# A change to a kernel

A Trainium2 kernel in raw Bass for eight cores. Each change is traced through the code before it is run; then its result is given, and at the end why.

## The inputs

From the reference program:

~~~python
kernel_name = 'mk_seq_preln_d1_jaxref_2048_707b64'
~~~

The reference program's inputs, by name, type and shape, before any split over the cores:

~~~text
L0_attn_x: float32 [4, 2048, 2048]
L0_attn_Wq: float32 [2048, 2048]
L0_attn_Wk: float32 [2048, 2048]
L0_attn_Wv: float32 [2048, 2048]
L0_attn_Wo: float32 [2048, 2048]
L0_attn_rms_w: float32 [2048]
L0_ffn_W1: float32 [8192, 2048]
L0_ffn_W2: float32 [2048, 8192]
L0_ffn_W3: float32 [8192, 2048]
~~~

## The kernel

This version passes the check below. Parts that the changes do not touch are left out, as marked.

~~~python
import itertools
import math
from contextlib import ExitStack
import numpy as np
import concourse.bass as bass
import concourse.mybir as mybir
from concourse.bass_utils import run_bass_kernel_spmd
F32 = mybir.dt.float32
BF16 = mybir.dt.bfloat16
AF = mybir.ActivationFunctionType
ALU = mybir.AluOpType
D = 2048
NH = 16
T = 1024
NTC = 8
C = 128
EPS = 1e-5
W2SCALE = 1.0 / math.sqrt(8192.0)
def _slopes():
    start = 2.0 ** (-(2.0 ** (-(math.log2(NH) - 3))))
    s = np.array([start * start ** i for i in range(NH)], dtype=np.float64)
    return np.exp(-s)
def _popcount_parity(a):
    v = a.copy()
    out = np.zeros_like(v)
# ... lines 26 to 29 left out
def rotary_tables(t0):
    freq = (1.0 / 1024.0) ** np.linspace(0.0, 1.0, 32)
    theta = np.arange(t0, t0 + T, dtype=np.float64)[:, None] * freq[None, :]
    theta = theta.reshape(NTC, C, 32).transpose(1, 0, 2).reshape(C, NTC * 32)
    return np.cos(theta).astype(np.float32), np.sin(theta).astype(np.float32)
def host_constants(core_id):
    import ml_dtypes
    r = _slopes()
    cosm, sinm = rotary_tables((core_id % 2) * T)
    cosp, sinp = rotary_tables((1 - core_id % 2) * T)
    idx = np.arange(C, dtype=np.float64)
    diff = idx[None, :] - idx[:, None]
    dmask = np.zeros((4, C, 4 * C))
    qdec = np.zeros((4, C, 4 * C))
    kd = np.zeros((C, NH))
    r128 = np.zeros((C, NH))
    for h in range(NH):
        g, cols = h // 4, slice(h % 4 * C, (h % 4 + 1) * C)
        dmask[g, :, cols] = np.where(diff >= 0, r[h] ** np.maximum(diff, 0.0), 0.0)
        qdec[g, :, cols] = (r[h] ** (idx + 1.0))[None, :]
        kd[:, h] = r[h] ** (C - 1.0 - idx)
# ... lines 51 to 61 stand in the diff
    nk, nm = K // 128, M // 128
    t = W.reshape(nk, 128, nm, 128).transpose(2, 1, 0, 3)
    return np.ascontiguousarray(t.reshape(nm, 128, nk * 128))
def tile_rhs(W):
    return np.ascontiguousarray(W.reshape(16, 128, 4, 512).transpose(2, 1, 0, 3).reshape(4, 128, 16 * 512))
def bitrev5(x):
    r = 0
    for b in range(5):
# ... lines 70 to 86 left out
def butterfly_plan():
# ... lines 88 to 92 left out
    for mi, m in enumerate(MORDER):
        level[m] = 0
        new = True
        while new:
            new = False
            for lv, bit in enumerate(LEVELS):
# ... lines 99 to 120 left out
def out_tiles():
    order = []
    for mblk in range(4):
# ... lines 124 to 132 left out
    for mblk in range(4):
        for i, (d, p) in enumerate(order[mblk]):
# ... lines 135 to 137 left out
def ahead(g, p, kind):
    if g == 0 and p < 3:
        return p + 3 * kind
    return 40 * g + 2 * p + kind
def own(g, m, kind):
    return 40 * g + 16 + 3 * m + kind
def outward(t, n):
    return 160 + 4 * t + n
# ... lines 146 to 158 left out
def turn_ahead(g, p):
    return 24 * g + p
def turn_own(g, m, q):
    return 24 * g + 8 + 2 * m + q
def build_program():
    nc = bass.Bass("TRN2", target_bir_lowering=False)
    s = Sems(nc)
    x_h = nc.dram_tensor("x", [T, D], F32, kind="ExternalInput")
    xa_h = nc.dram_tensor("xa", [T, D], F32, kind="ExternalInput")
    wq_h = nc.dram_tensor("wq_t", [4, 128, 8192], F32, kind="ExternalInput")
    wk_h = nc.dram_tensor("wk_t", [4, 128, 8192], F32, kind="ExternalInput")
    wv_h = nc.dram_tensor("wv_t", [4, 128, 8192], F32, kind="ExternalInput")
    wo_h = nc.dram_tensor("wo_t", [4, 128, 8192], F32, kind="ExternalInput")
# ... lines 172 to 188 stand in the diff
        with ExitStack() as st:
            if at:
                st.enter_context(nc.sbuf_tensor(f"under_{name}", [128, at // 2], BF16))
            return st.enter_context(nc.sbuf_tensor(name, [128, cols], dtype))
    def bank(name, cols, dtype, at):
        with ExitStack() as st:
            if at:
                st.enter_context(nc.psum_tensor(f"under_{name}", [128, at * 512], F32))
            return st.enter_context(nc.psum_tensor(name, [128, cols], dtype))
    xln = place("xln", 16 * T, BF16, 0)
    OT = place("OT", 16 * T, BF16, 32768)
    xlna = place("xlna", 16 * T, BF16, 65536)
    slotC, slotD, slotA, slotB = [place(f"slot{n}", 8192, BF16, 98304 + 16384 * i) for i, n in enumerate("CDAB")]
    slotE = place("slotE", 8192, BF16, 167936)
    WK, WV, WQ = (slotA, slotD, slotB, slotE), (slotB, slotE, slotC, slotA), (slotC, slotA, slotD, slotB)
# ... lines 204 to 210 stand in the diff
    qtok = place("qtok", 512, BF16, 190464)
    rotc = [place(f"rotc{i}", 256, F32, 191488 + 2048 * i) for i in range(2)]
    rots = [place(f"rots{i}", 256, F32, 192512 + 2048 * i) for i in range(2)]
    qkT = place("qkT", 1024, BF16, 195584)
    qdT = place("qdT", 512, BF16, 197632)
    stil = place("stil", 512, BF16, 198656)
    state = place("state", 512, F32, 199680)
    state_bf = place("state_bf", 512, BF16, 201728)
# ... lines 219 to 228 stand in the diff
    mv = [place(f"mv{i}", 2, F32, 210880 + 32 * i) for i in range(2)]
    lg = [place(f"lg{i}", 1, F32, 210944 + 32 * i) for i in range(2)]
    rstd = [place(f"rstd{i}", 1, F32, 211008 + 32 * i) for i in range(2)]
    omom = place("omom", 24 * NTC, F32, 211072)
    omv = place("omv", 2 * NTC, F32, 211840)
    oms = place("oms", NTC, F32, 211904)
    olg = place("olg", NTC, F32, 211936)
    orstd = place("orstd", NTC, F32, 211968)
    xs = [place(f"xs{i}", D, F32, at) for i, at in enumerate((167936, 131072, 139264, 147456))]
    xn2 = [place(f"xn2_{i}", D, BF16, 155648 + 4096 * i) for i in range(2)]
    hid = place("hid", 66 * T, BF16, 32768)
    wb1 = [place(f"wb1_{i}", 2048, BF16, at) for i, at in enumerate((176128, 167936))]
    wb3 = [place(f"wb3_{i}", 2048, BF16, at) for i, at in enumerate((180224, 172032))]
    gsil = [place(f"gsil{i}", T, BF16, 184320 + 2048 * i) for i in range(2)]
    htmp = [place(f"htmp{i}", T, BF16, 188416 + 2048 * i) for i in range(2)]
    w2land = [place(f"w2land{i}", 1024, F32, 192512 + 4096 * i) for i in range(4)]
    w2ring = [wb[i][:, 1024 * j: 1024 * (j + 1)] for wb, i in ((wb1, 0), (wb3, 0), (wb1, 1), (wb3, 1)) for j in range(2)]
    xpb = [t[:, :].bitcast(F32) for t in (gsil[0], gsil[1], htmp[0], htmp[1])]
# ... lines 247 to 257 stand in the diff
            return xln[:, (p - W2_RING) * 512:(p - W2_RING + 1) * 512]
        return w2ring[p % W2_RING][:, d * 512:(d + 1) * 512]
    HALF = [slice(0, 512), slice(512, 1024)]
    HEAD = [slice(h * 128, (h + 1) * 128) for h in range(4)]
    def quarter(n):
        return slice(n * 512, (n + 1) * 512)
    def col(k, half):
        return slice(k * T + half * 512, k * T + (half + 1) * 512)
    def row(k):
        return slice(k * T, (k + 1) * T)
    def of_chunk(k, tc):
        return slice(k * T + tc * 128, k * T + (tc + 1) * 128)
# ... lines 270 to 276 left out
    def sync_program(e):
        def load_x(n):
            if n >= 2:
                e.wait_ge(s("ln1_normed"), n - 1)
            src = xa_h if n < 8 else x_h
            e.dma_start(out=xland[n % 2][:, :], in_=src.ap()[n % 8 * 128:(n % 8 + 1) * 128, :]
                        ).then_inc(s(f"x_landed{n % 2}"), 16)
        def load_tables(g):
            if g:
                e.wait_ge(s("masked"), 8 * g)
                e.wait_ge(s("q_decayed"), 8 * g)
                e.wait_ge(s("o_copied"), 8 * g)
# ... lines 289 to 300 stand in the diff
                e.wait_ge(s("scored"), i)
                e.wait_ge(s("q_decayed"), i)
            e.wait_ge(s("rotated"), turn_own(g, m, 0) + 1)
            e.wait_ge(s("proj_act"), SCALAR_READ[own(g, m, 0)])
            e.dma_start_transpose(out=qkT[:, 512:1024].rearrange("p (h t) -> p h t", h=4), in_=ktok[m % 2][:, :]
                                  ).then_inc(s("qk_placed"), 16)
            e.wait_ge(s("rotated"), turn_own(g, m, 1) + 1)
            e.wait_ge(s("proj_act"), SCALAR_READ[own(g, m, 2)])
            e.dma_start_transpose(out=qkT[:, 0:512].rearrange("p (h t) -> p h t", h=4), in_=qtok[:, :]
                                  ).then_inc(s("qk_placed"), 16)
        def turn_o(i):
            e.wait_ge(s("o_copied"), i + 1)
            at = i * 512
            e.dma_start_transpose(out=OT[:, at:at + 512].rearrange("p (h t) -> p h t", h=4), in_=otok[:, :]
# ... lines 315 to 347 stand in the diff
            elif gi >= 4:
                e.wait_ge(s("w2_combined"), gi - 3)
            e.dma_start(out=w2land[gi % 4][:, :], in_=w2_h.ap()[gi // 32, gi % 32]).then_inc(s(f"w2_landed{gi % 4}"), 16)
        for i in range(8):
            e.wait_ge(s(f"out_stored{i}"), 16 * 4)
    def gpsimd_program(e):
        def load_piece(src, block, c, dst, name):
            cut = slice(c * 2048, (c + 1) * 2048)
            e.dma_start(out=dst[:, cut], in_=src.ap()[block][:, cut]).then_inc(s(name), 16)
        def load_next(g, x):
            if g == 0 and 1 <= x <= 4:
                load_piece(wq_h, 0, x - 1, WQ[0], "wq_landed")
            if g and x < 4:
                if x == 0:
                    e.wait_ge(s("proj_mm"), own(g - 1, 7, 0) + 1)
                load_piece(wq_h, g, x, WQ[g], "wq_landed")
            first = 5 if g == 0 else 4
            if x == first and g:
                e.wait_ge(s("proj_mm"), own(g - 1, 7, 2) + 1)
# ... lines 367 to 374 left out
            if g == 3 and x == 8:
                e.wait_ge(s("proj_mm"), ahead(3, 7, 1) + 1)
# ... lines 377 to 380 left out
        def rotate(n, j, dst):
# ... lines 382 to 385 left out
            o = dst[:, :].rearrange("p (h s d) -> p h s d", h=4, s=2)
            e.tensor_add(o[:, :, 0, 0:32], c[:, :, 0, :], r[:, :, 1, :])
            e.tensor_sub(o[:, :, 1, 0:32], c[:, :, 1, :], r[:, :, 0, :]).then_inc(s("rotated"), 1)
        def carry(g, u):
            e.wait_ge(s("state_updated"), 15 * g + u + 1)
            if u >= 7:
                i = 8 * g + u - 7
                if i:
                    e.wait_ge(s("o_mm"), i)
                e.tensor_copy(state_bf[:, :], state[:, :]).then_inc(s("state_cast"), 1)
            if u < 14:
# ... lines 397 to 407 stand in the diff
                if p == 0 and g:
                    carry(g - 1, 14)
                load_next(g, p)
                if p >= 2:
                    e.wait_ge(s("state_mm"), 15 * g + p - 1)
                elif g and p == 1:
                    e.wait_ge(s("qk_placed"), 32 * 8 * g)
                elif g:
                    e.wait_ge(s("state_mm"), 15 * g)
                    e.wait_ge(s("qk_placed"), 32 * (8 * g - 1))
                rotate(turn_ahead(g, p), ahead(g, p, 0), ktok[p % 2])
# ... lines 419 to 421 left out
                elif p and (g or p > 2):
                    carry(g, p - 1)
            for m in range(8):
# ... lines 425 to 429 left out
                    e.wait_ge(s("qk_placed"), 32 * (8 * g + m - 1))
                rotate(turn_own(g, m, 0), own(g, m, 0), ktok[m % 2])
                if m == 0:
                    carry(g, 7)
                if 8 * g + m:
                    e.wait_ge(s("qk_placed"), 32 * (8 * g + m))
                rotate(turn_own(g, m, 1), own(g, m, 2), qtok)
# ... lines 437 to 443 stand in the diff
            else:
                e.wait_ge(s("gate_mm"), mi - 1)
            e.dma_start(out=wb1[mi % 2][:, :], in_=w1_h.ap()[MORDER[mi]]).then_inc(s(f"w1_landed{mi % 2}"), 16)
            if mi >= 2:
                e.wait_ge(s("lin_mm"), mi - 1)
            e.dma_start(out=wb3[mi % 2][:, :], in_=w3_h.ap()[MORDER[mi]]).then_inc(s(f"w3_landed{mi % 2}"), 16)
    def tensor_program(e):
        def project(j, lhs, rhs):
            if j >= 3:
                e.wait_ge(s("proj_vec"), VECTOR_READ[j - 3])
                e.wait_ge(s("proj_act"), SCALAR_READ[j - 3])
# ... lines 455 to 469 stand in the diff
                e.wait_ge(s("masked"), i)
            for h in range(4):
                mm = e.matmul(pS[:, HEAD[h]], qkT[:, (4 + h) * 128:(5 + h) * 128], qkT[:, HEAD[h]], start=True, stop=True)
            mm.then_inc(s("scored"), 1)
        def attend(i):
            g, m = i // 8, i % 8
            e.wait_ge(s("masked"), i + 1)
# ... lines 477 to 480 left out
            for h in range(4):
                e.matmul(pO[:, HEAD[h]], stil[:, HEAD[h]], vtok[m % 2][:, HEAD[h]], start=True, stop=False)
                mm = e.matmul(pO[:, HEAD[h]], qdT[:, HEAD[h]], state_bf[:, HEAD[h]], start=False, stop=True)
            mm.then_inc(s("o_mm"), 1)
        def add_to_state(g, u):
            if u < 8:
                e.wait_ge(s("rotated"), turn_ahead(g, u) + 1)
                e.wait_ge(s("proj_act"), SCALAR_READ[ahead(g, u, 0)])
                e.wait_ge(s("proj_vec"), VECTOR_READ[ahead(g, u, 1)])
            else:
                e.wait_ge(s("v_decayed"), 7 * g + u - 7)
                e.wait_ge(s("rotated"), turn_own(g, u - 8, 0) + 1)
                e.wait_ge(s("proj_act"), SCALAR_READ[own(g, u - 8, 0)])
            if 15 * g + u:
                e.wait_ge(s("state_updated"), 15 * g + u)
# ... lines 496 to 518 stand in the diff
                if g and p == 1:
# ... lines 520 to 527 stand in the diff
                if g and p == 0:
                    score(8 * g - 1)
# ... lines 530 to 542 stand in the diff
                if m >= 1:
                    attend(i - 1)
                    add_to_state(g, 8 + m - 1)
        for t in range(8):
            for n in range(4):
                if t == 0:
                    e.wait_ge(s(f"wo_landed{n}"), 64)
                if n == 0:
                    e.wait_ge(s("o_placed"), 16 * (24 + t + 1))
                project(outward(t, n), lambda h: OT[:, o_cell(h, t)], WO[n])
                if t == 0 and n == 1:
# ... lines 554 to 559 stand in the diff
                              xln[:, col(k, half)], start=(k == 0), stop=(k == 15))
            return mm
        def lin(mi, half):
            for k in range(16):
# ... lines 564 to 578 stand in the diff
            e.wait_ge(s("gated"), mi + 1)
            e.matmul(pg[mi % 2][:, HALF[0]], H128s[:, :], htmp[mi % 2][:, HALF[0]], start=True, stop=True)
            e.matmul(pg[mi % 2][:, HALF[1]], H128s[:, :], htmp[mi % 2][:, HALF[1]], start=True,
                     stop=True).then_inc(s("had_mm"), 1)
        for mi in range(1, 64):
            par = mi % 2
            e.wait_ge(s(f"w1_landed{par}"), 16 * (mi // 2 + 1))
            if mi >= 2:
                e.wait_ge(s("hid_evac"), mi - 1)
            else:
                e.wait_ge(s("proj_vec"), VECTOR_READ[outward(7, 3)])
            for k in range(16):
                for half in range(2):
                    mm = e.matmul(pg[par][:, HALF[half]], wb1[par][:, k * 128:(k + 1) * 128],
                                  xln[:, col(k, half)], start=(k == 0), stop=(k == 15))
            mm.then_inc(s("gate_mm"), 1)
            hadamard(mi - 1)
# ... lines 596 to 598 left out
            for k in range(16):
                for half in range(2):
                    mm = e.matmul(pl[par][:, HALF[half]], wb3[par][:, k * 128:(k + 1) * 128],
                                  xln[:, col(k, half)], start=(k == 0), stop=(k == 15))
            mm.then_inc(s("lin_mm"), 1)
        def out_mm(mblk, at, tc):
            d, p = OUT_TILES[mblk][at]
            hs = SLOT_OF[2 * p + d] * T + tc * 128
            return e.matmul(p8[tc][:, :], hid[:, hs:hs + 128], w2_tile(mblk, d, p), start=(at == 0), stop=(at == 63))
        def tile_ready(mblk, at):
            d, p = OUT_TILES[mblk][at]
            e.wait_ge(s("w2_combined"), 32 * mblk + p + 1)
            if mblk == 0:
                e.wait_ge(s("butterflies"), ENDED_BY[2 * p + d])
# ... lines 613 to 626 stand in the diff
                for at in range(4):
                    mm = out_mm(mblk, at, tc)
                    if tc == (3 if mblk == 0 else 7):
                        mm.then_inc(s("out_tiles"), 1)
            for at in range(4, 60):
                tile_ready(mblk, at)
                for tc in range(8):
# ... lines 634 to 637 left out
            for tc in range(8):
                for at in range(60, 64):
# ... lines 640 to 642 left out
                    elif at == 63:
                        mm.then_inc(s("out_banks"), 1)
    def scalar_program(e):
        def root(tag, n):
            e.wait_ge(s(f"{tag}_aggr"), n + 1)
            if n >= 2:
                e.wait_ge(s(f"{tag}_normed"), n - 1)
# ... lines 650 to 660 stand in the diff
        def copy_v(j, i):
            e.wait_ge(s("proj_mm"), j + 1)
            if i >= 2:
                e.wait_ge(s("o_mm"), i - 1)
            e.activation(out=vtok[i % 2][:, :], in_=pP[j % 3][:, :], func=AF.Copy).then_inc(s("proj_act"), 1)
# ... lines 666 to 702 stand in the diff
                    e.wait_ge(s("state_mm"), 15 * g + p - 1)
                elif g and p == 1:
                    e.wait_ge(s("qk_placed"), 32 * 8 * g)
                elif g:
# ... lines 707 to 718 stand in the diff
                pass_part(own(g, m, 0), ktok[m % 2])
# ... lines 720 to 743 stand in the diff
                         scale=W2SCALE).then_inc(s("hid_evac"), 1)
        for mi in range(64):
            par = mi % 2
            e.wait_ge(s("gate_mm"), mi + 1)
            if mi >= 2:
                e.wait_ge(s("gated"), mi - 1)
            e.activation(out=gsil[par][:, :], in_=pg[par][:, :], func=AF.Silu).then_inc(s("silu"), 1)
# ... lines 751 to 759 left out
        for mblk in range(4):
# ... lines 761 to 765 left out
                e.wait_ge(s("out_added"), mblk * 8 + tc + 1)
                e.dma_start(out=out_h.ap()[tc * 128:(tc + 1) * 128, quarter(mblk)], in_=xpb[tc]).then_inc(s(f"out_stored{tc}"), 16)
    def vector_program(e):
        def measure(tag, n, src, part):
            return e.bn_stats(mom[n % 2][:, 6 * part:6 * part + 6], src[:, quarter(part)])
        def gather_moments(tag, n):
            e.wait_ge(s(f"{tag}_measured"), n + 1)
# ... lines 773 to 784 stand in the diff
            e.wait_ge(s(f"x_landed{n % 2}"), 16 * (n // 2 + 1))
            for part in range(3):
                measure("ln1", n, xland[n % 2], part)
            measure("ln1", n, xland[n % 2], 3).then_inc(s("ln1_measured"), 1)
            gather_moments("ln1", n)
        def norm_x(n):
            norm("ln1", n, xn[n % 2], xland[n % 2])
        def rotary_products(n, j, cos, sin, tc):
            e.wait_ge(s("proj_mm"), j + 1)
            if n >= 2:
                e.wait_ge(s("rotated"), n - 1)
            src = rotated_part(pP[j % 3])
            for dst, tab in ((rotc[n % 2], cos), (rots[n % 2], sin)):
                mul = e.tensor_mul(dst[:, :].rearrange("p (x d) -> p x d", d=32), src,
                                   tab[:, tc * 32:(tc + 1) * 32].unsqueeze(1).broadcast_to([128, 8, 32]))
            mul.then_inc(s("proj_vec"), 1)
        def decay_v(g, x, src):
            return e.tensor_mul(vdec[x % 2][:, :].rearrange("p (h d) -> p h d", h=4), src[:, :].rearrange("p (h d) -> p h d", h=4),
                                kds[:, 4 * g:4 * g + 4].unsqueeze(2).broadcast_to([128, 4, 128]))
        def decay_v_ahead(g, p):
            j = ahead(g, p, 1)
            e.wait_ge(s("proj_mm"), j + 1)
            if p >= 2:
                e.wait_ge(s("state_mm"), 15 * g + p - 1)
            elif g:
                e.wait_ge(s("state_mm"), 15 * g)
            decay_v(g, p, pP[j % 3]).then_inc(s("proj_vec"), 1)
        def decay_v_own(g, m):
            e.wait_ge(s("proj_act"), SCALAR_READ[own(g, m, 1)])
# ... lines 814 to 831 left out
        def mask(i):
# ... lines 833 to 835 left out
            e.tensor_mul(stil[:, :], pS[:, :], dms[:, :]).then_inc(s("masked"), 1)
        def keep_o(i):
# ... lines 838 to 841 left out
            e.bn_stats(omom[:, 24 * m + 6 * g:24 * m + 6 * g + 6], pO[:, :])
            e.tensor_mul(otok[:, :], pO[:, :], rmss[:, :]).then_inc(s("o_copied"), 1)
        def mean_square_o(t):
            e.wait_ge(s("o_copied"), 24 + t + 1)
            e.bn_aggr(omv[:, 2 * t:2 * t + 2], omom[:, 24 * t:24 * t + 24]).then_inc(s("rms_aggr"), 1)
            e.wait_ge(s("rms_aggr"), t + 1)
            e.scalar_tensor_tensor(oms[:, t:t + 1], omv[:, 2 * t:2 * t + 1], omv[:, 2 * t:2 * t + 1], omv[:, 2 * t + 1:2 * t + 2],
                                   ALU.mult, ALU.add).then_inc(s("rms_mean"), 1)
        e.memset(eps_sb[:, :], EPS).then_inc(s("eps_set"), 1)
# ... lines 851 to 861 stand in the diff
        measure_x(4)
# ... lines 863 to 872 stand in the diff
                if g and p == 1:
# ... lines 874 to 890 stand in the diff
                if m >= 1:
                    decay_q(i - 1)
                if m < 7:
# ... lines 894 to 901 stand in the diff
                    update_state(g, 8 + m - 1)
                    if g == 3:
                        mean_square_o(m - 1)
        def measure_sum(t, n):
            e.wait_ge(s("proj_vec"), VECTOR_READ[outward(t, n)])
            m = measure("ln2", t, xs[t % 4], n)
            if n == 3:
                m.then_inc(s("ln2_measured"), 1)
        for t in range(8):
            for n in range(4):
                j = outward(t, n)
# ... lines 913 to 915 left out
                e.wait_ge(s("proj_mm"), j + 1)
# ... lines 917 to 925 left out
                if t and n == 0:
                    norm("ln2", t - 1, xn2[(t - 1) % 2], xs[(t - 1) % 4])
# ... lines 928 to 930 left out
            gather_moments("ln2", t)
        norm("ln2", 7, xn2[1], xs[3])
# ... lines 933 to 939 left out
        def combine(gi):
# ... lines 941 to 944 left out
            elif mblk == 0 and p < W2_RING:
                e.wait_ge(s("lin_mm"), 64)
            elif mblk == 0:
                e.wait_ge(s("out_tiles"), TILES_UPTO[0, 0, p - W2_RING])
            elif p < W2_RING:
# ... lines 950 to 956 left out
        for mi in range(64):
# ... lines 958 to 965 left out
            e.tensor_mul(htmp[par][:, :], gsil[par][:, :], pl[par][:, :]).then_inc(s("gated"), 1)
# ... lines 967 to 980 left out
        for mblk in range(4):
# ... lines 982 to 1001 left out
def host_prep(inputs):
    x = np.asarray(inputs["L0_attn_x"], dtype=np.float32)
    wq_t = tile_rhs(np.asarray(inputs["L0_attn_Wq"], dtype=np.float32))
    wk_t = tile_rhs(np.asarray(inputs["L0_attn_Wk"], dtype=np.float32))
    wv_t = tile_rhs(np.asarray(inputs["L0_attn_Wv"], dtype=np.float32))
    wo_t = tile_rhs(np.asarray(inputs["L0_attn_Wo"], dtype=np.float32))
    w1_t = tile_lhsT(np.ascontiguousarray(np.asarray(inputs["L0_ffn_W1"], dtype=np.float32).T))
    w3_t = tile_lhsT(np.ascontiguousarray(np.asarray(inputs["L0_ffn_W3"], dtype=np.float32).T))
    w2T = np.ascontiguousarray(np.asarray(inputs["L0_ffn_W2"], dtype=np.float32).T)
    w2_t = np.ascontiguousarray(w2T.reshape(32, 2, 128, 4, 512).transpose(3, 0, 2, 1, 4).reshape(4, 32, 128, 1024))
    rms_w = np.asarray(inputs["L0_attn_rms_w"], dtype=np.float32).reshape(4, 1, 512)
    rms_rows = np.ascontiguousarray(np.broadcast_to(rms_w, (4, 128, 512)))
    in_maps = []
    zeros = np.zeros((T, D), dtype=np.float32)
    for core in range(8):
        b, half = core // 2, core % 2
        m = {"x": np.ascontiguousarray(x[b, half * T:(half + 1) * T, :]),
             "xa": np.ascontiguousarray(x[b, 0:T, :]) if half == 1 else zeros,
# ... lines 1020 to 1024 left out
def kernel(**inputs):
# ... lines 1026 to 1028 left out
    out = np.empty((4, 2048, D), dtype=np.float32)
    for core in range(8):
        b, half = core // 2, core % 2
        out[b, half * T:(half + 1) * T, :] = res.results[core]["out"]
    return out
~~~

## The check

Each version is built for the chip and then run in the instruction-level simulator with its race detector on. The run must end, and the outputs must be finite and agree with the reference within bounds. A version can fail by a data race, a semaphore race, a deadlock, NaN or inf, wrong values, a read of memory that it has not written, or a refusal by the build. The simulator fills memory that was never written with NaN and refuses most reads of bytes that still belong to an earlier tile. The race detector takes semaphore waits and drains, with what follows from them, as order. Queue order serves between TensorE's matmuls and transposes, except in the row-tile case below; on another engine it does not order a compute instruction's write after an earlier compute instruction's read, whatever the distance. It also counts as data races, when nothing orders them, two engines on one PSUM bank and 32-partition quadrant, reads included; two matmuls from different row tiles of one tiling mode into one bank and quadrant; and two Pool instructions in which different Q7 cores both read or both write the same 16 partitions, the cores being counted from each operand's start partition. A wait on an engine's compute instruction covers its earlier compute instructions. Most reads of SBUF or PSUM bytes last written under another tensor's name are refused, padding included.

## Change 1, to the kernel above

~~~diff
--- before.py
+++ after.py
@@ -51,11 +51,13 @@
         r128[:, h] = r[h] ** float(C)
     i = np.arange(128)
     H128 = np.where(_popcount_parity(i[:, None] & i[None, :]) == 0, 1.0, -1.0)
+    identity = np.eye(128).astype(ml_dtypes.bfloat16).view(np.float32)
+    hadamard = H128.astype(ml_dtypes.bfloat16).view(np.float32)
     return {
-        "cosm": cosm, "sinm": sinm, "cosp": cosp, "sinp": sinp,
+        "tables": np.ascontiguousarray(np.concatenate([cosm, sinm, cosp, sinp], axis=1)),
         "dmask": dmask.astype(np.float32), "qdec": qdec.astype(np.float32),
-        "kd": kd.astype(np.float32), "r128": r128.astype(np.float32),
-        "H128": H128.astype(ml_dtypes.bfloat16), "identity": np.eye(128).astype(ml_dtypes.bfloat16),
+        "small": np.ascontiguousarray(np.concatenate(
+            [identity, hadamard, kd.astype(np.float32), r128.astype(np.float32)], axis=1)),
     }
 def tile_lhsT(W):
     K, M = W.shape
@@ -172,17 +174,11 @@
     w1_h = nc.dram_tensor("w1_t", [64, 128, 2048], F32, kind="ExternalInput")
     w3_h = nc.dram_tensor("w3_t", [64, 128, 2048], F32, kind="ExternalInput")
     w2_h = nc.dram_tensor("w2_t", [4, 32, 128, 1024], F32, kind="ExternalInput")
+    tables_h = nc.dram_tensor("tables", [128, 1024], F32, kind="ExternalInput")
+    small_h = nc.dram_tensor("small", [128, 160], F32, kind="ExternalInput")
     rmsr_h = nc.dram_tensor("rms_rows", [4, 128, 512], F32, kind="ExternalInput")
-    cosm_h = nc.dram_tensor("cosm", [128, 256], F32, kind="ExternalInput")
-    sinm_h = nc.dram_tensor("sinm", [128, 256], F32, kind="ExternalInput")
-    cosp_h = nc.dram_tensor("cosp", [128, 256], F32, kind="ExternalInput")
-    sinp_h = nc.dram_tensor("sinp", [128, 256], F32, kind="ExternalInput")
     dm_h = nc.dram_tensor("dmask", [4, 128, 512], F32, kind="ExternalInput")
     qd_h = nc.dram_tensor("qdec", [4, 128, 512], F32, kind="ExternalInput")
-    kd_h = nc.dram_tensor("kd", [128, NH], F32, kind="ExternalInput")
-    r128_h = nc.dram_tensor("r128", [128, NH], F32, kind="ExternalInput")
-    H128_h = nc.dram_tensor("H128", [128, 128], BF16, kind="ExternalInput")
-    id_h = nc.dram_tensor("identity", [128, 128], BF16, kind="ExternalInput")
     out_h = nc.dram_tensor("out", [T, D], F32, kind="ExternalOutput")
     xp_hbm = nc.dram_tensor("xp_s", [NTC, 128, D], F32, kind="Internal")
     def place(name, cols, dtype, at):
@@ -204,7 +200,8 @@
     WO = [xlna[:, 0:8192], xlna[:, 8192:16384], slotC[:, :], slotD[:, :]]
     xland = [place(f"xland{i}", D, F32, 40960 + 8192 * i) for i in range(2)]
     xn = [place(f"xn{i}", D, BF16, 57344 + 4096 * i) for i in range(2)]
-    cosm, sinm, cosp, sinp = [place(n, 256, F32, 163840 + 1024 * i) for i, n in enumerate(("cosm_s", "sinm_s", "cosp_s", "sinp_s"))]
+    tables = place("tables_s", 1024, F32, 163840)
+    cosm, sinm, cosp, sinp = [tables[:, 256 * i:256 * (i + 1)] for i in range(4)]
     ktok = [place(f"ktok{i}", 512, BF16, 184320 + 1024 * i) for i in range(2)]
     vtok = [place(f"vtok{i}", 512, BF16, 186368 + 1024 * i) for i in range(2)]
     vdec = [place(f"vdec{i}", 512, BF16, 188416 + 1024 * i) for i in range(2)]
@@ -219,10 +216,9 @@
     otok = place("otok", 512, BF16, 202752)
     dms = place("dms", 512, F32, 203776)
     qds = place("qds", 512, F32, 205824)
-    idents = place("idents", 128, BF16, 209920)
-    H128s = place("H128s", 128, BF16, 210176)
-    kds = place("kds", NH, F32, 210432)
-    r128s = place("r128s", NH, F32, 210496)
+    small = place("small_s", 160, F32, 209920)
+    idents, H128s = small[:, 0:64].bitcast(BF16), small[:, 64:128].bitcast(BF16)
+    kds, r128s = small[:, 128:144], small[:, 144:160]
     rmss = place("rmss", 512, F32, 207872)
     eps_sb = place("eps_sb", 1, F32, 210624)
     mom = [place(f"mom{i}", 24, F32, 210688 + 96 * i) for i in range(2)]
@@ -247,11 +243,11 @@
     xpb += [xln[:, (24 + 2 * i) * 512:(26 + 2 * i) * 512].bitcast(F32) for i in range(4)]
     pP = [bank(f"pP{i}", 512, F32, i) for i in range(3)]
     pA = bank("pA", 512, F32, 3)
-    pX = [bank(f"pX{i}", 1024, BF16, 4 + 3 * i) for i in range(2)]
-    pS = bank("pS", 512, F32, 5)
-    pO = bank("pO", 512, F32, 6)
-    pg = [bank("pg0", T, F32, 4), bank("pg1", T, F32, 2)]
-    pl = [bank("pl0", T, F32, 0), bank("pl1", T, F32, 6)]
+    pS = bank("pS", 512, F32, 6)
+    pO = bank("pO", 512, F32, 7)
+    pX = [bank(f"pX{i}", 1024, BF16, 4 + i) for i in range(2)]
+    pg = [bank("pg0", T, F32, 6), bank("pg1", T, F32, 2)]
+    pl = [bank("pl0", T, F32, 0), bank("pl1", T, F32, 4)]
     p8 = [bank(f"p8_{i}", 512, F32, i) for i in range(8)]
     def w2_tile(mblk, d, p):
         if mblk == 0 and d == 1 and p >= W2_RING:
@@ -289,12 +285,6 @@
             e.dma_start(out=dms[:, :], in_=dm_h.ap()[g]).then_inc(s("masks_landed"), 16)
             e.dma_start(out=qds[:, :], in_=qd_h.ap()[g]).then_inc(s("masks_landed"), 16)
             e.dma_start(out=rmss[:, :], in_=rmsr_h.ap()[g]).then_inc(s("masks_landed"), 16)
-        def turn_normed(tag, n, dst, tc, src):
-            e.wait_ge(s(f"{tag}_normed"), n + 1)
-            e.dma_start_transpose(out=dst[:, :].rearrange("p (k t) -> p k t", t=T)[:, :, tc * 128:(tc + 1) * 128],
-                                  in_=src[:, :]).then_inc(s(f"{tag}_placed{n % 2}"), 16)
-        def turn_x(n):
-            turn_normed("ln1", n, xln, n % 8, xn[n % 2])
         def turn_qk(i):
             g, m = i // 8, i % 8
             if i:
@@ -315,33 +305,22 @@
                                   ).then_inc(s("o_placed"), 16)
         for n in range(10):
             load_x(n)
-            if n == 6:
+            if n == 7:
                 load_tables(0)
-        for n in range(8, 11):
-            turn_x(n)
-            load_x(n + 2)
         for g in range(4):
-            for p in range(3):
-                if g and p == 0:
-                    turn_qk(8 * g - 1)
-                    turn_o(8 * g - 2)
-                if g and p == 2:
-                    turn_o(8 * g - 1)
-                    load_tables(g)
+            if g:
+                turn_qk(8 * g - 1)
+                turn_o(8 * g - 2)
+                turn_o(8 * g - 1)
+                load_tables(g)
             for m in range(8):
                 if m >= 1:
                     turn_qk(8 * g + m - 1)
                 if m >= 2:
                     turn_o(8 * g + m - 2)
-                if g == 0 and m < 5:
-                    turn_x(11 + m)
-                if g == 0 and m < 3:
-                    load_x(13 + m)
         turn_qk(31)
         turn_o(30)
         turn_o(31)
-        for t in range(8):
-            turn_normed("ln2", t, xln, t, xn2[t % 2])
         for gi in range(128):
             if gi == 0:
                 e.wait_ge(s("gate_mm"), 1)
@@ -397,11 +376,12 @@
                 e.tensor_mul(state[:, :].rearrange("p (h d) -> p h d", h=4), state[:, :].rearrange("p (h d) -> p h d", h=4),
                              r128s[:, 4 * g:4 * g + 4].unsqueeze(2).broadcast_to([128, 4, 128])
                              ).then_inc(s("state_decayed"), 1)
+        e.wait_ge(s("small_landed"), 16)
+        e.wait_ge(s("tables_landed"), 16)
         for c in range(4):
             load_piece(wk_h, 0, c, WK[0], "wk_landed")
         for c in range(4):
             load_piece(wv_h, 0, c, WV[0], "wv_landed")
-        e.wait_ge(s("consts_landed"), 16 * 8)
         for g in range(4):
             for p in range(8):
                 x = 16 * g + p
@@ -437,7 +417,7 @@
         carry(3, 14)
         for mi in range(64):
             if mi == 0:
-                e.wait_ge(s("proj_mm"), own(3, 7, 0) + 1)
+                e.wait_ge(s("proj_mm"), outward(3, 3) + 1)
             elif mi == 1:
                 e.wait_ge(s("xp_stored0"), 16 * 2)
                 e.wait_ge(s("ln2_normed"), 5)
@@ -455,15 +435,15 @@
             for k in range(16):
                 mm = e.matmul(pP[j % 3][:, :], lhs(k), rhs[:, quarter(k)], start=(k == 0), stop=(k == 15))
             mm.then_inc(s("proj_mm"), 1)
-        def turn_rows(n):
-            e.wait_ge(s("ln1_normed"), n + 1)
+        def turn_normed(tag, n, src):
+            e.wait_ge(s(f"{tag}_normed"), n + 1)
             for half in range(2):
                 if n:
-                    e.wait_ge(s("xa_placed"), 2 * n - 1 + half)
+                    e.wait_ge(s(f"{tag}_placed"), 2 * n - 1 + half)
                 for k in range(8):
-                    t = e.transpose(pX[half][:, k * 128:(k + 1) * 128], xn[n % 2][:, (8 * half + k) * 128:(8 * half + k + 1) * 128],
+                    t = e.transpose(pX[half][:, k * 128:(k + 1) * 128], src[:, (8 * half + k) * 128:(8 * half + k + 1) * 128],
                                     idents[:, :])
-                t.then_inc(s("xa_turned"), 1)
+                t.then_inc(s(f"{tag}_turned"), 1)
         def score(i):
             e.wait_ge(s("qk_placed"), 32 * (i + 1))
             if i:
@@ -496,23 +476,26 @@
             for h in range(4):
                 mm = e.matmul(pA[:, HEAD[h]], ktok[u % 2][:, HEAD[h]], vdec[u % 2][:, HEAD[h]], start=True, stop=True)
             mm.then_inc(s("state_mm"), 1)
-        e.wait_ge(s("consts_landed"), 16 * 8)
+        e.wait_ge(s("small_landed"), 16)
+        turn_normed("ln1", 0, xn[0])
+        turn_normed("ln1", 1, xn[1])
         e.wait_ge(s("wk_landed"), 64)
         for p in range(3):
-            turn_rows(p)
-            e.wait_ge(s("xa_placed"), 2 * (p + 1))
+            e.wait_ge(s("ln1_placed"), 2 * (p + 1))
             project(ahead(0, p, 0), lambda k: xlna[:, of_chunk(k, p)], WK[0])
+            if p == 0:
+                turn_normed("ln1", 2, xn[0])
         e.wait_ge(s("wv_landed"), 64)
         for p in range(3):
             project(ahead(0, p, 1), lambda k: xlna[:, of_chunk(k, p)], WV[0])
             if p == 0:
-                turn_rows(3)
+                turn_normed("ln1", 3, xn[1])
             else:
                 add_to_state(0, p - 1)
         for g in range(4):
             for p in range(0 if g else 3, 8):
                 if g == 0:
-                    e.wait_ge(s("xa_placed"), 2 * (p + 1))
+                    e.wait_ge(s("ln1_placed"), 2 * (p + 1))
                 if p == 0:
                     e.wait_ge(s("wk_landed"), 64 * (g + 1))
                 project(ahead(g, p, 0), lambda k: xlna[:, of_chunk(k, p)], WK[g])
@@ -520,8 +503,8 @@
                     attend(8 * g - 1)
                 if p:
                     add_to_state(g, p - 1)
-                if g == 0 and p < 7:
-                    turn_rows(p + 1)
+                if g == 0:
+                    turn_normed("ln1", p + 1, xn[(p + 1) % 2])
                 if p == 0:
                     e.wait_ge(s("wv_landed"), 64 * (g + 1))
                 project(ahead(g, p, 1), lambda k: xlna[:, of_chunk(k, p)], WV[g])
@@ -530,13 +513,15 @@
             for m in range(8):
                 i = 8 * g + m
                 if g == 0:
-                    e.wait_ge(s(f"ln1_placed{m % 2}"), 16 * (m // 2 + 1))
+                    e.wait_ge(s("ln1_placed"), 2 * (8 + m + 1))
                 project(own(g, m, 0), lambda k: xln[:, of_chunk(k, m)], WK[g])
                 if m == 0:
                     add_to_state(g, 7)
                 project(own(g, m, 1), lambda k: xln[:, of_chunk(k, m)], WV[g])
                 if m >= 1:
                     score(i - 1)
+                if g == 0 and m < 7:
+                    turn_normed("ln1", 9 + m, xn[(9 + m) % 2])
                 if m == 0:
                     e.wait_ge(s("wq_landed"), 64 * (g + 1))
                 project(own(g, m, 2), lambda k: xln[:, of_chunk(k, m)], WQ[g])
@@ -554,6 +539,8 @@
                     score(31)
                 if t == 0 and n == 2:
                     attend(31)
+                if t and n == 2:
+                    turn_normed("ln2", t - 1, xn2[(t - 1) % 2])
         def gate(mi, half):
             for k in range(16):
                 mm = e.matmul(pg[mi % 2][:, HALF[half]], wb1[mi % 2][:, k * 128:(k + 1) * 128],
@@ -564,15 +551,14 @@
                 mm = e.matmul(pl[mi % 2][:, HALF[half]], wb3[mi % 2][:, k * 128:(k + 1) * 128],
                               xln[:, col(k, half)], start=(k == 0), stop=(k == 15))
             return mm
-        e.wait_ge(s("ln2_placed0"), 32)
-        e.wait_ge(s("ln2_placed1"), 32)
+        e.wait_ge(s("ln2_placed"), 8)
         e.wait_ge(s("w1_landed0"), 16)
         gate(0, 0)
         e.wait_ge(s("w3_landed0"), 16)
         e.wait_ge(s("proj_vec"), VECTOR_READ[outward(7, 2)])
         lin(0, 0)
-        e.wait_ge(s("ln2_placed0"), 64)
-        e.wait_ge(s("ln2_placed1"), 64)
+        turn_normed("ln2", 7, xn2[1])
+        e.wait_ge(s("ln2_placed"), 16)
         gate(0, 1).then_inc(s("gate_mm"), 1)
         lin(0, 1).then_inc(s("lin_mm"), 1)
         def hadamard(mi):
@@ -613,14 +599,14 @@
         for mblk in range(4):
             for at in range(4):
                 tile_ready(mblk, at)
-            for tc in ((4, 5, 0, 1, 6, 7, 2, 3) if mblk == 0 else range(8)):
+            for tc in ((6, 7, 0, 1, 4, 5, 2, 3) if mblk == 0 else range(8)):
                 if mblk:
                     e.wait_ge(s("out_added"), (mblk - 1) * 8 + tc + 1)
-                elif tc == 4:
+                elif tc == 6:
                     e.wait_ge(s("hid_evac"), 63)
                 elif tc == 0:
                     e.wait_ge(s("gated"), 63)
-                elif tc == 6:
+                elif tc == 4:
                     hadamard(63)
                 elif tc == 2:
                     e.wait_ge(s("hid_evac"), 64)
@@ -650,11 +636,12 @@
             e.activation(out=lg[n % 2][:, :], in_=mv[n % 2][:, 1:2], func=AF.Ln, bias=eps_sb[:, :]).then_inc(s(f"{tag}_log"), 1)
             e.wait_ge(s(f"{tag}_log"), n + 1)
             e.activation(out=rstd[n % 2][:, :], in_=lg[n % 2][:, :], func=AF.Exp, scale=-0.5).then_inc(s(f"{tag}_rstd"), 1)
-        def place_rows(n):
+        def place_normed(tag, n, dst, tc):
             for half in range(2):
-                e.wait_ge(s("xa_turned"), 2 * n + half + 1)
-                e.activation(out=xlna[:, :].rearrange("p (k t) -> p k t", t=T)[:, 8 * half:8 * half + 8, n * 128:(n + 1) * 128],
-                             in_=pX[half][:, :].rearrange("p (k t) -> p k t", t=128), func=AF.Copy).then_inc(s("xa_placed"), 1)
+                e.wait_ge(s(f"{tag}_turned"), 2 * n + half + 1)
+                e.activation(out=dst[:, :].rearrange("p (k t) -> p k t", t=T)[:, 8 * half:8 * half + 8, tc * 128:(tc + 1) * 128],
+                             in_=pX[half][:, :].rearrange("p (k t) -> p k t", t=128), func=AF.Copy
+                             ).then_inc(s(f"{tag}_placed"), 1)
         def pass_part(j, dst):
             e.wait_ge(s("proj_vec"), VECTOR_READ[j])
             e.activation(out=passed_part(dst), in_=passed_part(pP[j % 3]), func=AF.Copy).then_inc(s("proj_act"), 1)
@@ -666,37 +653,37 @@
         def load_x_again(t):
             if t == 0:
                 e.wait_ge(s("proj_mm"), own(3, 7, 0) + 1)
-            elif t < 3:
-                e.wait_ge(s("proj_mm"), own(3, 7, 1) + 1)
-            elif t == 3:
+            elif t < 4:
                 e.wait_ge(s("proj_mm"), own(3, 7, 2) + 1)
             else:
                 e.wait_ge(s(f"xp_stored{t % 4}"), 16 * (t // 4))
                 e.wait_ge(s("ln2_normed"), t - 3)
             e.dma_start(out=xs[t % 4][:, :], in_=x_h.ap()[t * 128:(t + 1) * 128, :]).then_inc(s(f"x_again{t % 4}"), 16)
+        def load_x(n):
+            e.wait_ge(s("ln1_normed"), n - 1)
+            e.dma_start(out=xland[n % 2][:, :], in_=x_h.ap()[(n - 8) * 128:(n - 7) * 128, :]
+                        ).then_inc(s(f"x_landed{n % 2}"), 16)
         def rms_root(t):
             e.wait_ge(s("rms_mean"), t + 1)
             e.activation(out=olg[:, t:t + 1], in_=oms[:, t:t + 1], func=AF.Ln, bias=eps_sb[:, :]).then_inc(s("rms_log"), 1)
             e.wait_ge(s("rms_log"), t + 1)
             e.activation(out=orstd[:, t:t + 1], in_=olg[:, t:t + 1], func=AF.Exp, scale=-0.5).then_inc(s("rms_rstd"), 1)
-        for dst, src in ((idents, id_h), (cosp, cosp_h), (sinp, sinp_h), (kds, kd_h), (r128s, r128_h),
-                         (cosm, cosm_h), (sinm, sinm_h), (H128s, H128_h)):
-            e.dma_start(out=dst[:, :], in_=src.ap()).then_inc(s("consts_landed"), 16)
+        e.dma_start(out=small[:, :], in_=small_h.ap()).then_inc(s("small_landed"), 16)
+        e.dma_start(out=tables[:, :], in_=tables_h.ap()).then_inc(s("tables_landed"), 16)
         e.wait_ge(s("eps_set"), 1)
         root("ln1", 0)
         root("ln1", 1)
-        place_rows(0)
+        place_normed("ln1", 0, xlna, 0)
+        place_normed("ln1", 1, xlna, 1)
         root("ln1", 2)
         pass_part(ahead(0, 0, 0), ktok[0])
-        place_rows(1)
+        place_normed("ln1", 2, xlna, 2)
         pass_part(ahead(0, 1, 0), ktok[1])
-        place_rows(2)
         root("ln1", 3)
-        place_rows(3)
+        place_normed("ln1", 3, xlna, 3)
         e.wait_ge(s("state_mm"), 1)
         pass_part(ahead(0, 2, 0), ktok[0])
         root("ln1", 4)
-        root("ln1", 5)
         for g in range(4):
             for p in range(0 if g else 3, 8):
                 if p >= 2:
@@ -707,12 +694,15 @@
                     e.wait_ge(s("state_mm"), 15 * g)
                     e.wait_ge(s("qk_placed"), 32 * (8 * g - 1))
                 pass_part(ahead(g, p, 0), ktok[p % 2])
-                if g == 0 and p < 7:
-                    place_rows(p + 1)
+                if g == 0 and p == 7:
+                    load_x(10)
                 if g == 0:
-                    root("ln1", p + 3)
+                    place_normed("ln1", p + 1, xlna if p < 7 else xln, (p + 1) % 8)
+                    root("ln1", p + 2)
             for m in range(8):
                 i = 8 * g + m
+                if g == 0 and m < 5:
+                    load_x(11 + m)
                 e.wait_ge(s("state_mm"), 15 * g + 8 + m - 1)
                 if m >= 2:
                     e.wait_ge(s("qk_placed"), 32 * (i - 1))
@@ -720,24 +710,23 @@
                 if g == 3 and m == 7:
                     load_x_again(0)
                 copy_v(own(g, m, 1), i)
-                if g == 0 and m < 5:
-                    root("ln1", 11 + m)
-                if g == 3 and m == 7:
-                    load_x_again(1)
-                    load_x_again(2)
+                if g == 0 and m < 6:
+                    root("ln1", 10 + m)
+                if g == 0 and m < 7:
+                    place_normed("ln1", 9 + m, xln, 1 + m)
                 if i:
                     e.wait_ge(s("qk_placed"), 32 * i)
                 pass_part(own(g, m, 2), qtok)
                 if g == 3 and m:
                     rms_root(m - 1)
-        load_x_again(3)
         rms_root(7)
         for t in range(8):
+            if t < 7:
+                load_x_again(t + 1)
             e.wait_ge(s("proj_vec"), VECTOR_READ[outward(t, 3)])
             e.dma_start(out=xp_hbm.ap()[t], in_=xs[t % 4][:, :]).then_inc(s(f"xp_stored{t % 4}"), 16)
-            if 1 <= t <= 4:
-                load_x_again(t + 3)
             root("ln2", t)
+            place_normed("ln2", t, xln, t)
         def keep_hidden(mi):
             e.wait_ge(s("had_mm"), mi + 1)
             e.activation(out=hid[:, row(MORDER[mi])], in_=pg[mi % 2][:, :], func=AF.Copy,
@@ -773,12 +762,8 @@
             e.bn_aggr(mv[n % 2][:, :], mom[n % 2][:, :]).then_inc(s(f"{tag}_aggr"), 1)
         def norm(tag, n, dst, src):
             e.wait_ge(s(f"{tag}_rstd"), n + 1)
-            if tag == "ln1" and 2 <= n < 10:
-                e.wait_ge(s("xa_turned"), 2 * n - 2)
-            elif tag == "ln1" and n >= 10:
-                e.wait_ge(s(f"ln1_placed{n % 2}"), 16 * (n // 2 - 4))
-            elif n >= 2:
-                e.wait_ge(s(f"ln2_placed{n % 2}"), 16 * (n // 2))
+            if n >= 2:
+                e.wait_ge(s(f"{tag}_turned"), 2 * n - 2)
             e.tensor_scalar(dst[:, :], src[:, :], mv[n % 2][:, 0:1], rstd[n % 2][:, :], ALU.subtract, ALU.mult
                             ).then_inc(s(f"{tag}_normed"), 1)
         def measure_x(n):
@@ -851,11 +836,13 @@
         for n in range(3):
             measure_x(n)
             norm_x(n)
-        e.wait_ge(s("consts_landed"), 16 * 8)
-        for p in range(3):
-            rotary_products(turn_ahead(0, p), ahead(0, p, 0), cosp, sinp, p)
+        e.wait_ge(s("small_landed"), 16)
+        e.wait_ge(s("tables_landed"), 16)
+        rotary_products(turn_ahead(0, 0), ahead(0, 0, 0), cosp, sinp, 0)
+        rotary_products(turn_ahead(0, 1), ahead(0, 1, 0), cosp, sinp, 1)
         measure_x(3)
         norm_x(3)
+        rotary_products(turn_ahead(0, 2), ahead(0, 2, 0), cosp, sinp, 2)
         decay_v_ahead(0, 0)
         decay_v_ahead(0, 1)
         update_state(0, 0)
@@ -863,10 +850,10 @@
         norm_x(4)
         decay_v_ahead(0, 2)
         update_state(0, 1)
-        measure_x(5)
-        norm_x(5)
         for g in range(4):
             for p in range(0 if g else 3, 8):
+                if g == 0:
+                    measure_x(p + 2)
                 rotary_products(turn_ahead(g, p), ahead(g, p, 0), cosp, sinp, p)
                 if g and p == 0:
                     decay_q(8 * g - 1)
@@ -874,17 +861,15 @@
                     keep_o(8 * g - 1)
                 if p:
                     update_state(g, p - 1)
-                if g == 0:
-                    measure_x(p + 3)
                 decay_v_ahead(g, p)
                 if g and p == 0:
                     mask(8 * g - 1)
                 if g == 0:
-                    norm_x(p + 3)
+                    norm_x(p + 2)
             for m in range(8):
                 i = 8 * g + m
-                if g == 0 and m < 5:
-                    measure_x(11 + m)
+                if g == 0 and m < 6:
+                    measure_x(10 + m)
                 rotary_products(turn_own(g, m, 0), own(g, m, 0), cosm, sinm, m)
                 if m == 0:
                     update_state(g, 7)
@@ -894,8 +879,8 @@
                     decay_v_own(g, m)
                 if m >= 1:
                     mask(i - 1)
-                if g == 0 and m < 5:
-                    norm_x(11 + m)
+                if g == 0 and m < 6:
+                    norm_x(10 + m)
                 rotary_products(turn_own(g, m, 1), own(g, m, 2), cosm, sinm, m)
                 if m >= 1:
                     keep_o(i - 1)
~~~

### Trace

1. The hunks in order.
   - Host constants: `tables` [128,1024] and `small` [128,160] replace eight inputs; idents, H128s, kds and r128s become views.
   - PSUM: pS to bank 6, pO to 7, pX to 4 and 5, pg0 to 6-7, pl1 to 4-5.
   - Sync queue: x and ln2 DMA transposes are removed; load_x(10..15) move to the scalar queue.
   - Pool: waits on `small_landed` and `tables_landed`; the w1 tile 0 wait becomes `outward(3, 3) + 1`.
   - Tensor: `turn_normed` makes all 16 ln1 turns and 8 ln2 turns.
   - Scalar: `place_normed`, load_x and load_x_again reordered.
   - Vector: norm waits on `_turned`; measure_x schedule shifted by one.

2. Constants. idents is 64 fp32 columns bitcast to 128 bf16, at 209920; H128s at +256, kds at +512 = 210432, r128s at 210496; the end is 210560, before eps_sb at 210624. Tables: 4096 bytes at 163840, ending at 167936 = slotE. Same addresses as before. `kds[:, 4*g:4*g+4]` works on a view. xn2 spans 155648 to 163840, so it does not reach tables. Host side: concatenating identity (64), hadamard (64), 16 and 16 gives 160. The host packing of in_maps is left out at 1020 to 1024; it presumably spreads host_constants.

3. Are bitcast identity bits damaged as fp32? The DMA is fp32 to fp32, a plain copy on the ACT queue. The bytes pass. Could the fp32 view be a NaN pattern? bf16 1.0 pairs are 0x3F803F80 or BF80 mixes, finite. Closed.

4. Banks. pX of 1024 bf16 is 2 KiB, one bank each (4, 5). pP 0-2, pA 3, pS 6, pO 7. A bf16 transpose writes pairs of aligned words with even counts, so the Trainium skill's transpose rule in the PSUM page is met. Bank users: pX written by PE, read by ACT. For each half, turn n waits `_placed >= 2n-1+half`: n=1, half 0 needs 1 (half 0 of n=0 placed), half 1 needs 2. Correct. ln2 starts at n=0 with no wait: does ln2 turn 0 collide with ACT's last ln1 read? PE waited `ln1_placed >= 32`... for m=7: 2*(16)=32. Yes, closed.

5. Early order on PE: turn 0, turn 1, project p=0 (placed >= 2), turn 2 from xn[0], project p=1 (>= 4), p=2 (>= 6). Scalar: root 0, root 1, place 0, place 1, root 2, pass_part(0), place 2. Turn 2 needs ln1_normed >= 3: vector runs measure/norm 0..2 before any rotary product, and norm 2 needs `ln1_rstd` 3, which scalar gives at root 2 after place 1, and `ln1_turned >= 2`, turn 0. Project p=0 comes before turn 2. pass_part(ahead(0,0,0)) waits for VECTOR_READ of rotary product 0; that needs project 0 and norm 2 done. place 2 follows turn 2. No cycle.

6. Next: project p=2 needs placed 6: place 2. Vector: rotary 0, rotary 1, measure 3, norm 3 (rstd 4 from scalar root 3, after pass_part(1); turned >= 4). Then rotary 2. Scalar: root 3 after pass 1, place 3 needs turn 3, which PE does after project(ahead(0,0,1)). That projection is j=3, needing VECTOR_READ[0] and SCALAR_READ[0]. Fine. Turn 3 waits normed 4. Then project j=4 needs reads of j=1, j=5 of j=2: SCALAR_READ[2] is pass_part(2), which waits state_mm >= 1. add_to_state(0,0) runs at p=1 after project j=4, needing decay_v_ahead(0,0), which vector does after rotary 2. Good. VECTOR_READ numbering is left out at 146 to 158: does it count proj_vec in order of emission? Before: rotary 0,1,2, then decay 0,1,2. After: the same proj_vec order. Closed.

7. measure_x(4) on vector: x_landed; load_x(4) from sync waits normed >= 3. It sits before decay_v_ahead(0,2); norm 4 needs rstd 5 from scalar root 4, which follows pass_part(2), which needs state_mm 1. add_to_state(0,0) needs decay_v 0, done. Norm 4 needs turned >= 6: turn 2. Fine.

8. Group 0 loop, p=3: PE needs placed 8 (place 3). project, add_to_state(0,2), turn 4 (normed 5), project. Vector p=3: measure 5, rotary, update_state(0,2), decay, norm 5 (rstd 6, turned 8: turn 3). Scalar p=3: pass_part, place 4, root 5. Turn 4 needs norm 4, done earlier. root 5 needs aggr 6: measure 5. p=7: PE turns 8 (own 0), scalar load_x(10), place 8 in xln, root 9; vector measure 9, norm 9. load_x(10) waits normed >= 9: norm 8 at vector p=6, which needs root 8 in scalar at p=6. Good. No cycle. root(n) also waits normed n-1 and is satisfied.

9. Group 0, m: PE m=0 waits placed 18 (place 8). Turn 9+m after project V, normed 10+m. Vector m=0: measure 10, rotary, update 7, ..., norm 10. Scalar m=0: load_x(11) waits normed >= 10: norm 9 at vector p=7 needs root 9, emitted at scalar p=7. Good. Then pass_part, copy_v, root 10, place 9 needing turn 9, normed 10 = norm 9. m=1: load_x(12) waits normed 11 (norm 10). PE turn 10 at m=1 needs normed 11. m=5: measure 15, norm 15, turn 14 in PE. m=6: turn 15, place 15. Turn 9+m for norm 10+m: turned >= 2n-2 = 18+2m, i.e. turns through 8+m. Good. Sync load_x(8), load_x(9) precede; load_x(9) waits normed 8. load_tables(0) at n==7.

10. Is xland written by two queues ordered? load_x(10) writes xland[0] after normed >= 9 (norm 8 done); load_x(8) landed earlier. Semaphore x_landed0 is incremented by sync (8) and then ACT (10): ACT's increment follows norm 8, which waited x_landed0 >= 80. Ordered. xland at 40960 lies under OT (32768 to 65536); OT writes per chunk i at 512*i columns, 1024 bytes: chunk i=8 reaches 40960, group 1; chunk 24 ends within xn at 57344. xland's last reads are norm 15 at m=5 and xn's last read is turn 15 at m=6 of group 0. turn_o(8) comes far later. Same as the old pattern in address terms, but is it ordered? turn_o waits o_copied 9, vector queue after norm 15; xn: turn 15 by PE precedes o_mm of attend(8), covered through o_copied. Closed.

11. xln writes by ACT while PE projects: row chunks disjoint. ln2 overwriting xln: place_normed("ln2", 0) occurs at outward t; PE finished own(3,7,2) by queue order before the turn. The wait `ln2_turned` covers earlier PE reads. xln also was read only by projections. Good.

12. ln2 order. PE at t, n=2: turn t-1, waits ln2_normed >= t. Vector runs norm t-1 at t, n==0, which needs rstd t (root t-1) and, for t-1>=2, turned 2(t-1)-2, turn t-3 done at PE t-2. Norm at t,n=0 stands after or before reading j; PE's projects n=0,1 proceed on pP rotation of three; n=2 is project before the turn. Vector must serve j-3 first, no dependence on the turn. Scalar t: load_x_again(t+1), proj_vec of (t,3), store, root t, place t. place t needs turn t, PE at t+1, n=2. load_x_again(t+1) for t+1>=4 waits `ln2_normed` t-2: norm t-3. Vector at t+1 needs xs landed of x_again(t+1), issued by scalar at step t before place t. Good: x_again(t+2) is issued after place t, which needs turn t at (t+1, 2).

13. Vector (t+1, 0..2): does it need x_again(t+1)? Issued. SCALAR_READ for outward: lines 453-454 wait only counts; unchanged order of proj_act. Vector's norm t at (t+1, 0) needs root t, scalar issued after proj_vec (t,3). Fine.

14. load_x_again addresses: xs[0] 167936 is slotE = WK[3]; read by own(3,7,0). xs[1..3] at 131072, 139264 and 147456: slotA ends at 147456, so xs1, xs2 lie in slotA = WQ[1], WV[3]? The lists are WK, WV, WQ; C 98304, D 114688, A 131072, B 147456. Group 3: WK E, WV A, WQ B. xs1, xs2 wait own(3,7,2)+1, later than WV's last read. xn2 at 155648 in slotB: read by own(3,7,2); vector norm ln2 0 follows project reads. Good.

15. w1 tile 0: wb1_0 at 176128 is in slotE upper half; the wait moves to outward(3,3)+1, later. wb1_0 176128 to 180224 holds WK[3]; safe. Would w1 wait stall? No cycle: Pool idle then. wb1_1 at 167936 waits as before, xs[0] last use at t=4: `xp_stored0` 32 and normed 5. Good.

16. FFN banks. pg0 = 6-7 (pS, pO), pl0 = 0-1, pg1 = 2-3, pl1 = 4-5. gate(0,0) writes bank 6: pS last read mask(31), pO (bank 7) last read keep_o(31) by vector, both before the ln2 norms that PE waits `ln2_placed >= 8` for. placed 8 covers rows 0-3, half 0. lin(0,0) in bank 0: pP0 last is outward(7,1)/(7,3)? outward(7,3)=191, 191%3=2; 190%3=1, 189%3=0. VECTOR_READ outward(7,2) covers banks 0 and 1. Bank 2 is left to 191 and pg1 waits outward(7,3). `turn_normed("ln2", 7)` writes pX 4-5 after lin(0,0); gate(0,1) waits placed 16. pl1 in banks 4-5: first written at mi=1, after ACT read pX (placed 16 waited). pg1 at 2-3: pA bank 3, done long before. Good.

17. Does turn 7 deadlock? It needs normed 8: vector norm 7 after the outward loop needs root 7, scalar t=7, and turned 12. Scalar place 6 needs turn 6 at PE t=7, n=2. Good.

18. Ending order of p8: banks 6,7 = pg0, after `hid_evac` 63 (mi=62, even, pg0). Banks 0,1 = pl0, after gated 63 (mi=62). Banks 4,5 = pl1, after gated 64, which hadamard(63) waits. Banks 2,3 = pg1, hid_evac 64. The permutation (6,7,0,1,4,5,2,3) matches. Silu of pg0 for mi=62 precedes.

19. Removed waits: gpsimd consts wait moved up front; Pool reads r128s after small. PE H128s: waited small. ln1_placed is now incremented only by ACT and ln2_placed likewise, so the unsuffixed names must exist in `Sems`, whose lines are left out; `Sems(nc)` called by name looks lazy. A bf16 operand view of an fp32 tensor: the `xpb` views, which go the other way (bf16 to fp32), show bitcast slices work. The `idents[:, :]` transposes match bf16 xn and pX.

20. Does xn race? norm(n) overwrites xn[n%2] after turned 2n-2: both halves of turn n-2. Good. mv/rstd pairing is unchanged. ACT's queue DMA load_x writes xland while vector measured it: normed >= n-1 means norm n-2 is done. Good.

21. Forecast: riskiest is pX shared between PE and ACT in banks 4-5, closed by `e.wait_ge(s(f"{tag}_placed"), 2 * n - 1 + half)`. The dependency chains traced close without a cycle, so a pass is expected, with residual doubt in lines left out.

Verdict before the run: it passes the check (chance of passing: 77 in 100).

### Result

The version passed the check. It also gave the right result on a Trainium2 chip.

## Why change 1 passed

A near version failed with a data race:

~~~text
PsumBankConflict: PSUM bank conflict (core 0): PE WRITE(pg0) and the earlier Activation READ(pX0) both use PSUM bank 4, partitions 0-31, and nothing orders them: the earlier instruction is Activation instruction #258 and engine PE is only synchronized with Activation instructions through #257.
Prior Instruction I-12670 : ACT Activation out=[dt.bfloat16@xln_set+768:[[16384, 128], [1024, 8], [1, 128]]] in=[dt.bfloat16@pX0_set:[[1024, 128], [1, 1024]], 0, 1, 0] func=ActivationFunctionType.Copy  update:S[ln2_placed]++1
[cut]
~~~

From that version to this one:

~~~diff
--- before.py
+++ after.py
@@ -244,9 +244,9 @@
     pP = [bank(f"pP{i}", 512, F32, i) for i in range(3)]
     pA = bank("pA", 512, F32, 3)
-    pS = bank("pS", 512, F32, 5)
-    pO = bank("pO", 512, F32, 6)
-    pX = [bank(f"pX{i}", 1024, BF16, 4 + 3 * i) for i in range(2)]
-    pg = [bank("pg0", T, F32, 4), bank("pg1", T, F32, 2)]
-    pl = [bank("pl0", T, F32, 0), bank("pl1", T, F32, 6)]
+    pS = bank("pS", 512, F32, 6)
+    pO = bank("pO", 512, F32, 7)
+    pX = [bank(f"pX{i}", 1024, BF16, 4 + i) for i in range(2)]
+    pg = [bank("pg0", T, F32, 6), bank("pg1", T, F32, 2)]
+    pl = [bank("pl0", T, F32, 0), bank("pl1", T, F32, 4)]
     p8 = [bank(f"p8_{i}", 512, F32, i) for i in range(8)]
     def w2_tile(mblk, d, p):
@@ -600,12 +600,12 @@
             for at in range(4):
                 tile_ready(mblk, at)
-            for tc in ((4, 5, 0, 1, 6, 7, 2, 3) if mblk == 0 else range(8)):
+            for tc in ((6, 7, 0, 1, 4, 5, 2, 3) if mblk == 0 else range(8)):
                 if mblk:
                     e.wait_ge(s("out_added"), (mblk - 1) * 8 + tc + 1)
-                elif tc == 4:
+                elif tc == 6:
                     e.wait_ge(s("hid_evac"), 63)
                 elif tc == 0:
                     e.wait_ge(s("gated"), 63)
-                elif tc == 6:
+                elif tc == 4:
                     hadamard(63)
                 elif tc == 2:
~~~

The easiest place to break is `gate(0, 0)`. It starts after `e.wait_ge(s("ln2_placed"), 8)`, which covers only row tiles 0 to 3, while ACT may still be copying ln2 tile 6 out of pX. The last turn queued before it is ln2 tile 6, at t = 7. That turn waits for `ln2_placed` 11 and 12, so ACT's read of tile 6 (counts 13 and 14) is not covered.

In the near version `pX` stood at `4 + 3 * i` and `pg0` at 4, so gate(0, 0) wrote bank 4 while ACT could read pX0 there. The message names exactly this: `xln_set+768` is tile 6 (6 × 128), first half, with nothing ordering it. #257 is likely root 6's Exp, known through `ln2_normed`.

Here pX takes banks 4 and 5 and `pg0` takes 6 and 7, which hold pS and pO during the attention phase. Apart from turn 7, which waits for tile 6's copies half by half, banks 4 and 5 are next written by `pl1` at mi = 1, after `e.wait_ge(s("ln2_placed"), 16)`.

The rule is in the check and the message: PE and ACT on one bank and quadrant need an order. The Trainium skill's PSUM page calls such a collision a hardware error. The before-kernel shared bank 4 safely because pX served only the xa rows, long before the gate. In the near version turn 7 would also overwrite gate(0, 0)'s bank 4 result (not run); here it does not.

The trace in hindsight. Step 16 decided it: "gate(0,0) writes bank 6", and pl1 in 4 and 5 waits for placed 16. Step 21 named a different risk, the wait between successive turns; before the gate that wait reaches only through tile 5, so it does not order the gate against ACT's reads of tile 6.

Step 3 is false: "bf16 1.0 pairs are 0x3F803F80 or BF80 mixes". That fits the Hadamard part only; an identity row holds a single 1.0, so its word is 0x3F800000 or the subnormal 0x00003F80, still finite.

Step 2 guessed the host packing, step 6 the unseen `VECTOR_READ` counts, step 16 the place of keep_o(31), and step 19 that `Sems` makes new names. The passing run settles these for this version.

To carry over. When transposes through PSUM are moved next to a following matmul phase, list which bank each still-pending evacuation reads and compare it with the banks of the matmuls that start on a partial count. A wait for half the tiles does not cover the copies of the rest.
